# A change to a kernel

A Trainium2 kernel in raw Bass. Each change is traced through the code before it is run; then its result is given, and at the end why.

## The inputs

From the reference program:

~~~python
kernel_name = 'mk_perceiver_d1_seqx_r4_9c2898'
~~~

The reference program's inputs, by name, type and shape:

~~~text
x: float32 [16, 64, 1024]
ctx_4096: float32 [16, 1024, 1024]
L0_xattn_x1_scale: float32 [1]
L0_xattn_x1_zp: float32 [1]
L0_xattn_x2_scale: float32 [1]
L0_xattn_x2_zp: float32 [1]
L0_attn_Wqkv: float32 [1024, 1088]
L0_attn_Wo: float32 [1024, 1024]
L0_ffn_weight: float32 [1024, 1024]
L0_ffn_bias: float32 [1024]
L0_ffn_gate_w: float32 [8, 1024]
L0_ffn_in_channel_scale: float32 [8, 1024]
L0_ffn_out_channel_scale: float32 [8, 1024]
~~~

## The kernel

This version passes the check below. Parts that the changes do not touch are left out, as marked.

~~~python
from contextlib import ExitStack
import numpy as np
import concourse.bass as bass
from concourse import mybir
F32 = mybir.dt.float32
F16 = mybir.dt.float16
BF16 = mybir.dt.bfloat16
U8 = mybir.dt.uint8
FP8 = mybir.dt.float8e4
I16 = mybir.dt.int16
I32 = mybir.dt.int32
ALU = mybir.AluOpType
ACT = mybir.ActivationFunctionType
AX = mybir.AxisListType
P = 128
B, S, H = 16, 64, 1024
TILES = B * S // P
NH, D = 32, 32
NQKV = NH * D + 2 * D
KT = H // P
E = 8
HALF = 512
# ... lines 23 to 25 left out
C_W, C_LN, C_ATT, C_XS = 256.0, 1024.0, 16.0, 16.0
# ... lines 27 to 29 left out
XBUFS = 4
# ... lines 31 to 44 left out
class Step:
    def __init__(self, i):
        self.i = i
        self.next, self.front, self.middle = i + 1 < TILES, 0 <= i < TILES, 1 <= i <= TILES
        self.back = i >= 2
    def is_step(self, *steps):
        return self.i in steps
    def use(self, name):
        return TURNS[name, self.i - (name not in ("T10", "T11", "Tk")) + 2 * (name == "T0")]
    def bank(self, name):
        return self.use(name) % 2
    def turn(self, name):
        return self.use(name) // 2
# ... lines 58 to 75 left out
        self.e, self.sem, self.n = e, sem, 0
# ... lines 77 to 88 left out
def build(nc, x, context, wqkv, wo, w_t, bias, quant_in, small_in, scales_in, alibi, out):
    ctx = ExitStack()
    with ctx:
        def sb(name, shape, dt):
            return ctx.enter_context(nc.sbuf_tensor(name, shape, dt))
        def sem(name):
            return ctx.enter_context(nc.semaphore(name))
# ... lines 96 to 98 left out
        sgn = sb("sgn", [P, KT, H], FP8)
# ... lines 100 to 108 left out
        insc, outsc = scales[:, 0, :], scales[:, 1, :]
# ... lines 110 to 124 left out
        X = [sb(f"X{k}", [P, H], F32) for k in range(XBUFS)]
        XL = sb("XL", [P, H], F32)
# ... lines 127 to 130 left out
        XS = [sb(f"XS_{p}", [P, KT, P], F16) for p in ("hi", "lo")]
        ln2T = sb("ln2T", [P, KT, P], F32)
# ... lines 133 to 139 left out
        tok = sb("tok", [P, H], F32)
        st = [sb(f"st{k}", [P, 2, 6], F32) for k in range(3)]
        small = sb("small", [P, 21], F32)
        mv = [small[:, 2 * k:2 * k + 2] for k in range(3)]
        rstd = [small[:, 6 + 2 * k:8 + 2 * k] for k in range(3)]
# ... lines 145 to 150 left out
        rT = sb("rT", [4 * E, P], F16)
        C = ctx.enter_context(nc.psum_tensor("C", [P, 2, HALF], F32))
        T = ctx.enter_context(nc.psum_tensor("T", [P, 2, HALF], F32))
        R = ctx.enter_context(nc.psum_tensor("R", [P, 4, HALF], F32))
# ... lines 155 to 161 left out
        s_lw = [sem(f"s_lw{k}") for k in range(KT)]
        s_x = [sem(f"s_x{k}") for k in range(2)]
        s_scales = sem("s_scales")
        s_out = sem("s_out")
# ... lines 166 to 172 left out
        s_rstd = [sem(f"s_rstd{k}") for k in range(3)]
# ... lines 174 to 180 left out
        s_T1 = sem("s_T1")
# ... lines 182 to 186 left out
        s_v = sem("s_v")
# ... lines 188 to 200 left out
        s_Ta = sem("s_Ta")
# ... lines 202 to 204 left out
        s_xl2 = sem("s_xl2")
        s_x2b = sem("s_x2b")
        s_T2 = sem("s_T2")
# ... lines 208 to 212 left out
        s_is = sem("s_is")
        s_xs = sem("s_xs")
        s_xshi = sem("s_xshi")
        s_os = sem("s_os")
        s_ose = sem("s_ose")
# ... lines 218 to 223 stand in the diff
        s_pool = sem("s_pool")
        x_v = x.rearrange("b s h -> (b s) h").rearrange("(t p) h -> t p h", p=P)
        out_v = out.rearrange("b s h -> (b s) h").rearrange("(t p) h -> t p h", p=P)
        ctx_v = context.rearrange("b (k p) n -> b p k n", p=P)
        wqkv_v = wqkv.rearrange("(k p) n -> p k n", p=P)
# ... lines 229 to 232 left out
        def weight_uses(kind):
            return uses(1, ITEMS - 1) + {"wo": 1, "ffn": 2}[kind]
        def weight_piece(k):
            return ring[:, k, :].rearrange("p (k n) -> p k n", k=2)
        def subtract_max(e, t, h, b):
            rows = Pr[:, b, h * HALF:(h + 1) * HALF].rearrange("p (g k) -> p g k", k=S)
            e.wait_ge(s_mx, t * 4 + 2 * h + b + 1)
            e.tensor_tensor(rows, rows, mx[:, b, 8 * h:8 * h + 8].unsqueeze(2).broadcast_to([P, 8, S]),
                            ALU.subtract).then_inc(s_sub[b], 1)
        def ln1_out(s):
            return tok if s.is_step(2) else XL
        def attT_half(part, h):
            return attT[part][:, 4 * h:4 * h + 4, :].rearrange("p g (b t) -> p b g t", b=2)
        scales_raw = [X[2 + k][0:4 * E, :] for k in range(2)]
        def project_to(m, n):
# ... lines 248 to 253 stand in the diff
        @block.sync
        def _(e):
            def load_piece(slot, use, dst, src):
                at_least(e, s_rf[slot], use)
# ... lines 258 to 270 left out
            def first_half(s):
# ... lines 272 to 274 left out
                if s.is_step(0):
                    e.dma_start(X[1][:, :], x_v[1]).then_inc(s_x[1], 16)
# ... lines 277 to 288 left out
                if s.is_step(0):
                    for k in range(KT):
                        e.dma_start(wqkv_raw[k], wqkv_v[:, k, :]).then_inc(s_lw[k], 16)
                if s.is_step(1):
                    for k in range(KT // 2):
                        load_piece(k, weight_uses("wo"), weight_piece(k), wo_v[:, 2 * k:2 * k + 2, :])
                    for k in range(KT // 2):
                        load_piece(k, weight_uses("ffn"), weight_piece(k), wt_v[:, 2 * k:2 * k + 2, :])
# ... lines 297 to 303 stand in the diff
            chain = Chain(e, s_pool)
            link = chain.link
            e.memset(rs[:, 3:4], 0.0).then_inc(s_warm, 1)
            e.memset(bfill[:, BRING * H // 2:], BASE_PAIR).then_inc(s_fill, 1)
# ... lines 308 to 319 left out
            def inv_std(k, t):
                e.wait_ge(s_st[k], t + 1)
                link(e.tensor_tensor(rstd[k][:, 0:1], mv[k][:, 1:2], consts[:, 1:2], ALU.add))
                e.tensor_tensor(rstd[k][:, 1:2], rstd[k][:, 0:1], consts[:, 0:1], ALU.pow)\
                    .then_inc(s_rstd[k], 1)
            def with_row_sum(t):
                e.wait_ge(s_row, t + 1)
                x_t = X[t % XBUFS]
                e.tensor_tensor(x_t[:, :], x_t[:, :], rowsum[:, 1:2].broadcast_to([P, H]), ALU.add)\
                    .then_inc(s_xc, 1)
# ... lines 330 to 336 stand in the diff
                cols, x_t = slice(n * HALF, (n + 1) * HALF), X[t % XBUFS]
                e.wait_ge(s_fe, t * 2 + n + 1)
                if n == 0:
                    e.wait_ge(s_x2b, t + 1)
                e.tensor_tensor(x_t[:, cols], x_t[:, cols], XL[:, cols], ALU.add).then_inc(s_y, 1)
            def entry():
                inv_std(0, 0)
                with_row_sum(0)
                inv_std(0, 1)
                with_row_sum(1)
            def step_1():
                subtract_max(e, 0, 0, 1)
                subtract_max(e, 0, 1, 1)
                inv_std(1, 1)
                inv_std(0, 2)
                subtract_max(e, 1, 0, 1)
                subtract_max(e, 1, 1, 1)
                inv_std(0, 3)
                inv_std(2, 0)
                with_row_sum(2)
                with_bias(0)
                with_row_sum(3)
                inv_std(2, 1)
# ... lines 360 to 369 stand in the diff
                    subtract_max(e, s.i - 1, 1, 1)
                total(s.i - 2, 0)
                total(s.i - 2, 1)
            def second_half(s):
                if s.is_step(-1):
# ... lines 375 to 381 stand in the diff
                if s.next and not s.is_step(2):
                    inv_std(0, s.i + 1)
                if s.middle:
                    if not s.is_step(2):
                        inv_std(2, s.i - 1)
                    with_bias(s.i - 1)
# ... lines 388 to 391 left out
        def _(e):
            def hi_part(dst, src, scale, done):
                e.activation(dst, src, ACT.Identity, scale=scale).then_inc(done, 1)
            def load_x(t):
                if t < XBUFS:
                    e.wait_ge(s_prep, 3)
                else:
                    e.wait_ge(s_out, 16 * (t - XBUFS + 1))
                e.dma_start(X[t % XBUFS][:, :], x_v[t]).then_inc(s_x[t % 2], 16)
# ... lines 401 to 411 left out
            def wo_hi(k):
                e.wait_ge(s_ld[k], (weight_uses("wo") + 1) * 16)
                if k == 0:
                    e.wait_ge(s_wlo, KT)
                e.activation(Wo[0][:, 2 * k:2 * k + 2, :], weight_piece(k), ACT.Identity, scale=C_W)\
                    .then_inc(s_whi, 1)
            def sign(k):
                e.wait_ge(s_ld[k], (weight_uses("ffn") + 1) * 16)
                e.activation(sgn[:, 2 * k:2 * k + 2, :], weight_piece(k), ACT.Sign, scale=1.0,
                             saturate=False).then_inc(s_rf[k], 1)
            def exp(s, h, b):
                m = s.i - 1
                cols = slice(h * HALF, (h + 1) * HALF)
                e.wait_ge(s_sub[b], m * 2 + h + 1)
                e.activation(Pr[:, b, cols], Pr[:, b, cols], ACT.Exp).then_inc(s_exp, 1)
            def outscale_copy(s):
# ... lines 428 to 433 stand in the diff
                t = s.i - 2
                e.wait_ge(s_y, t * 2 + 2)
                e.dma_start(out_v[t:t + 1].rearrange("o p h -> (o p) h"), X[t % XBUFS][:, :])\
                    .then_inc(s_out, 16)
            def pt_hi(s, h, b):
                n = (s.i - 1) * 4 + 2 * h + b
                e.wait_ge(s_PT, n + 1)
                at_least(e, s_pv, n - 1)
                hi_part(PT[0][:, b, :], T[:, s.bank(f"PT{h}{b}"), :], 1.0, s_pthi)
            def ta_hi(s, h):
                m = s.i - 1
                e.wait_ge(s_Ta, m * 2 + h + 1)
                at_least(e, s_wo, m * 2)
                e.activation(attT_half(0, h), T[:, s.bank(f"Ta{h}"), :]
                             .rearrange("p (b g t) -> p b g t", b=2, t=S),
                             ACT.Identity, scale=C_ATT).then_inc(s_tahi, 1)
            def t1_hi(s, c):
                e.wait_ge(s_T1, s.i * 2 + c + 1)
# ... lines 452 to 461 left out
            def v_copy(s):
# ... lines 463 to 465 left out
                for b in range(2):
                    for h in range(2):
                        last = e.activation(hi[h * S:(h + 1) * S, b, h * D:(h + 1) * D],
                                            C[b * S:(b + 1) * S, 0, D:2 * D], ACT.Identity, scale=dq)
                last.then_inc(s_vhi, 1)
            def t2_copy(s, c):
                m = s.i - 1
                e.wait_ge(s_T2, m * 2 + c + 1)
                hi_part(ln2T[:, 4 * c:4 * c + 4, :].rearrange("p k t -> p (k t)"),
                        T[:, s.bank(f"T2{c}"), :], 1.0, s_free[s.bank(f"T2{c}")])
# ... lines 476 to 480 left out
            def k_hi(s):
# ... lines 482 to 485 left out
                for j in range(2):
                    last = e.activation(kbd[0][:, :, j * S:(j + 1) * S],
                                        T[:, s.bank("Tk"), 0:P].rearrange("p (b k) -> p b k", b=2),
                                        ACT.Identity, scale=pair_sb[:, j:j + 1])
                last.then_inc(s_khi, 1)
# ... lines 491 to 496 left out
            def router_exp(s):
                m = s.i - 1
                e.wait_ge(s_nmx, m + 1)
                e.activation(rt[:, E:2 * E], rt[:, 0:E], ACT.Exp, bias=rs[:, 0:1]).then_inc(s_rexp, 1)
            def rt_copy(s):
                m = s.i - 1
                e.wait_ge(s_rT, m + 1)
                at_least(e, s_os, m)
                hi_part(rT[:, :], T[0:4 * E, s.bank("rT"), :].bitcast(F16)[:, 0:P], 1.0,
                        s_free[s.bank("rT")])
            def xs_hi(s, c):
                m = s.i - 1
                e.wait_ge(s_xs, m * 2 + c + 1)
# ... lines 510 to 512 left out
            e.dma_start(X[0][:, :], x_v[0]).then_inc(s_x[0], 16)
# ... lines 514 to 544 left out
            def step_1(s, ahead):
# ... lines 546 to 589 left out
                router_exp(s)
                ta_hi(ahead, 1)
                conv(2, 4)
                rt_copy(s)
                conv(2, 5)
                xs_hi(s, 0)
                xs_hi(s, 1)
                conv(2, 6)
                conv(2, 7)
# ... lines 599 to 607 stand in the diff
                if b:
                    outscale_copy(s)
                if m:
                    exp(s, 0, 0)
                    exp(s, 0, 1)
                    pt_hi(s, 0, 0)
                    pt_hi(s, 0, 1)
            def second_half(s):
                if s.is_step(-1):
                    return entry()
                if s.is_step(0):
# ... lines 619 to 624 stand in the diff
                if m and not s.is_step(2):
                    exp(s, 1, 0)
                    exp(s, 1, 1)
                    pt_hi(s, 1, 0)
                    pt_hi(s, 1, 1)
                if f and not s.is_step(2):
                    conv(s.i, 7)
                if m and not s.is_step(2):
                    ta_hi(s, 0)
                    ta_hi(s, 1)
# ... lines 635 to 673 left out
        def _(e):
            chain = Chain(e, s_dve)
            link = chain.link
            def lo_part(dst, src, hi, scale, done):
                if scale == 1.0:
                    e.tensor_tensor(dst, src, hi, ALU.subtract).then_inc(done, 1)
                else:
                    e.scalar_tensor_tensor(dst, src, scale, hi, ALU.mult, ALU.subtract)\
                        .then_inc(done, 1)
            e.memset(bfill[:, 0:BRING * H // 2], BASE_PAIR).then_inc(s_fill, 1)
# ... lines 684 to 686 left out
            e.tensor_tensor(qS12, qS1, qS2, ALU.mult).then_inc(s_prep, 1)
# ... lines 688 to 705 left out
            def wo_lo(k):
                e.wait_ge(s_whi, KT + k + 1)
                hi, lo = (w[:, 2 * k:2 * k + 2, :] for w in Wo)
                lo_part(lo, weight_piece(k), hi, C_W, s_rf[k])
            def scales_by_part():
                e.wait_ge(s_const, 16)
                e.wait_ge(s_scales, 32)
                for k in range(2):
                    part, raw = scales[:, k, :], scales_raw[k]
                    link(e.tensor_copy(part, raw))
                    link(e.tensor_scalar(part, part, sign_sb, None, ALU.mult))
                    last = e.scalar_tensor_tensor(part, raw, lower_sb, part, ALU.mult, ALU.add)
                    if k == 0:
                        link(last)
                last.then_inc(s_prep, 1)
            def half_stats(k, src, h):
                link(e.bn_stats(st[k][:, h, :], src[:, h * HALF:(h + 1) * HALF]))
            def stats(k, src, halves=(0, 1)):
# ... lines 724 to 726 left out
                e.bn_aggr(mv[k][:, :], st[k][:, :, :].rearrange("p a s -> p (a s)")).then_inc(s_st[k], 1)
            def norm(k, t, dst, src, ins_done):
                e.wait_ge(s_rstd[k], t + 1)
# ... lines 730 to 732 left out
            def norm0(t, rows, between=lambda: None):
                if rows is XL:
                    e.wait_ge(s_T2, (t - 2) * 2)
                else:
                    at_least(e, s_Ta, (t - 1) * 2)
                e.wait_ge(s_rstd[0], t + 1)
# ... lines 739 to 756 left out
            def x1(s):
# ... lines 758 to 760 left out
                e.scalar_tensor_tensor(src[:, :], C[:, :, :].rearrange("p a n -> p (a n)"), qS12,
                                       src[:, :], ALU.mult, ALU.add).then_inc(s_x1, 1)
                e.wait_ge(s_x1, s.i + 1)
                stats(1, src)
            def norm1(s):
                if s.is_step(2):
                    e.wait_ge(s_Ta, 4)
                elif s.back:
                    e.wait_ge(s_y, (s.i - 1) * 2)
                norm(1, s.i, ln1_out(s), X[s.i % XBUFS], lambda ins: ins.then_inc(s_xl1, 1))
# ... lines 771 to 776 left out
            def v_lo(s):
                e.wait_ge(s_vhi, s.i + 1)
                hi, lo = vbd[s.i % 2]
                for b in range(2):
                    for h in range(2):
                        at = (slice(h * S, (h + 1) * S), b, slice(h * D, (h + 1) * D))
                        last = e.scalar_tensor_tensor(lo[at], C[b * S:(b + 1) * S, 0, D:2 * D],
                                                      1.0 / (C_W * C_LN), hi[at],
                                                      ALU.mult, ALU.subtract)
                last.then_inc(s_v, 1)
# ... lines 787 to 790 left out
            def k_lo(s):
                bank = s.bank("Tk")
                e.wait_ge(s_khi, s.i + 1)
                for j in range(2):
                    at = (slice(None), slice(None), slice(j * S, (j + 1) * S))
                    last = e.scalar_tensor_tensor(kbd[1][at], T[:, bank, 0:P]
# ... lines 797 to 799 left out
                last.then_inc(s_free[bank], 1)
            def scores_in(t, h, b):
# ... lines 802 to 805 left out
                cols = slice(h * HALF, (h + 1) * HALF)
                e.scalar_tensor_tensor(Pr[:, b, cols], R[:, 2 * b + h, :], SCALE, alibi_sb[:, cols],
                                       ALU.mult, ALU.add).then_inc(s_stt, 1)
            def row_max(t, h, b):
                e.wait_ge(s_stt, t * 4 + 2 * h + b + 1)
                e.tensor_reduce(mx[:, b, 8 * h:8 * h + 8], Pr[:, b, h * HALF:(h + 1) * HALF]
                                .rearrange("p (g k) -> p g k", k=S), AX.X, ALU.max).then_inc(s_mx, 1)
            def pt_lo(s, h, b):
                bank = s.bank(f"PT{h}{b}")
                e.wait_ge(s_pthi, (s.i - 1) * 4 + 2 * h + b + 1)
                lo_part(PT[1][:, b, :], T[:, bank, :], PT[0][:, b, :], 1.0, s_free[bank])
            def attn_rows(s, h, b):
                n = (s.i - 1) * 4 + 2 * h + b
                e.wait_ge(s_pv, n + 1)
                at_least(e, s_an, n)
                u = R[:, 2 * b + h, 0:4 * UNITS].rearrange("p (u w) -> p u w", w=UNITS)
                link(e.reciprocal(rcp[:, :, :], u[:, :, 2 * D:UNITS]))
                o = tok[:, (2 * b + h) * 256:(2 * b + h + 1) * 256]
                e.tensor_tensor(o.rearrange("p (u h d) -> p u h d", u=4, h=2),
                                u[:, :, 0:2 * D].rearrange("p u (h d) -> p u h d", h=2),
                                rcp[:, :, :].unsqueeze(3).broadcast_to([P, 4, 2, D]),
                                ALU.mult).then_inc(s_an, 1)
            def ta_lo(s, h):
                bank = s.bank(f"Ta{h}")
                e.wait_ge(s_tahi, (s.i - 1) * 2 + h + 1)
                for b in range(2):
                    last = e.scalar_tensor_tensor(
                        attT_half(1, h)[:, b, :, :],
                        T[:, bank, b * 256:(b + 1) * 256].rearrange("p (g t) -> p g t", t=S),
                        C_ATT, attT_half(0, h)[:, b, :, :], ALU.mult, ALU.subtract)
                last.then_inc(s_free[bank], 1)
            def x2(s, n):
                m = s.i - 1
                x_m = X[m % XBUFS]
                e.wait_ge(s_wo, m * 2 + n + 1)
                cols = slice(n * HALF, (n + 1) * HALF)
                e.scalar_tensor_tensor(x_m[:, cols], project_to(m, n), 1.0 / (C_W * C_ATT), x_m[:, cols],
                                       ALU.mult, ALU.add).then_inc(s_x2, 1)
                e.wait_ge(s_x2, m * 2 + n + 1)
                if n == 0:
# ... lines 846 to 857 stand in the diff
            def router_max(s):
                m, bank = s.i - 1, s.bank("rl")
                e.wait_ge(s_rl, m + 1)
                e.tensor_copy(rt[:, 0:E], T[:, bank, 0:E]).then_inc(s_free[bank], 1)
                e.wait_ge(s_free[bank], s.turn("rl") + 1)
                e.tensor_reduce(rs[:, 0:1], rt[:, 0:E], AX.X, ALU.max, negate=True).then_inc(s_nmx, 1)
            def router_probs(s):
                m = s.i - 1
                e.wait_ge(s_rexp, m + 1)
                link(e.tensor_reduce(rs[:, 1:2], rt[:, E:2 * E], AX.X, ALU.add))
                link(e.reciprocal(rs[:, 2:3], rs[:, 1:2]))
                link(e.tensor_scalar(rt[:, 2 * E:3 * E], rt[:, E:2 * E], rs[:, 2:3], None, ALU.mult))
                at_least(e, s_rT, m)
                r2 = rt[:, 2 * E:3 * E].unsqueeze(1).broadcast_to([P, 2, E])
                link(e.tensor_copy(rstack[:, 0:2, :], r2))
                e.tensor_tensor(rstack[:, 2:4, :], r2, rstack[:, 0:2, :], ALU.subtract)\
                    .then_inc(s_rst, 1)
            def xs(s, c):
                m, bank, sl = s.i - 1, s.bank(f"is{c}"), slice(4 * c, 4 * c + 4)
                e.wait_ge(s_is, m * 2 + c + 1)
                rows = ln2T[:, sl, :].rearrange("p k t -> p (k t)")
                e.scalar_tensor_tensor(rows, T[:, bank, :], C_XS, rows, ALU.mult, ALU.mult)\
                    .then_inc(s_xs, 1)
            def xs_lo(s, c):
                m, bank, sl = s.i - 1, s.bank(f"is{c}"), slice(4 * c, 4 * c + 4)
                e.wait_ge(s_xshi, m * 2 + c + 1)
                lo_part(XS[1][:, sl, :], ln2T[:, sl, :], XS[0][:, sl, :], 1.0, s_free[bank])
            def result(s, n):
                t = s.i - 2
# ... lines 887 to 893 stand in the diff
                scores_in(m, 0, 1)
                row_max(m, 0, 0)
                subtract_max(e, m, 0, 0)
            def softmax_rest(m):
                scores_in(m, 1, 0)
                row_max(m, 0, 1)
                scores_in(m, 1, 1)
# ... lines 901 to 909 stand in the diff
                if m:
                    pt_lo(s, 0, 0)
                    pt_lo(s, 0, 1)
                if b:
                    result(s, 0)
                if m:
                    attn_rows(s, 0, 0)
                    attn_rows(s, 0, 1)
                    pt_lo(s, 1, 0)
                    pt_lo(s, 1, 1)
# ... lines 920 to 943 left out
            def step_1(s, ahead):
# ... lines 945 to 996 left out
                result(ahead, 0)
                t1_lo(ahead, 0)
                t1_lo(ahead, 1)
                result(ahead, 1)
            def second_half(s):
                f, m, n = s.front, s.middle, s.next
                if s.is_step(-1):
                    return entry()
                if s.is_step(0):
# ... lines 1006 to 1011 stand in the diff
                    ta_lo(s, 1)
                if f and not s.is_step(2):
                    norm1(s)
                if n and not s.is_step(2):
                    stats0(s.i + 1)
                if m and not s.is_step(2):
                    x2(s, 0)
# ... lines 1019 to 1058 left out
        def _(e):
# ... lines 1060 to 1063 left out
            low, high = range(KT // 2), range(KT // 2, KT)
            def k_low(ks):
                return ks[0] == 0
            def bank_for(s, name):
                bank = s.bank(name)
                at_least(e, s_free[bank], s.turn(name))
                return bank
            def emptied(s, name):
                e.wait_ge(s_free[s.bank(name)], s.turn(name) + 1)
# ... lines 1073 to 1076 left out
            def t0(s):
                bank = bank_for(s, "T0")
                e.wait_ge(s_a, s.i + 2)
                for k in range(KT):
                    at = slice(k * P, (k + 1) * P)
                    last = e.transpose(T[:, bank, :].bitcast(F16)[:, at], a16[:, at], ident_h[:, :])
                last.then_inc(s_T0, 1)
            def context(t, pair, s=None):
# ... lines 1085 to 1102 left out
                def rows(k):
# ... lines 1104 to 1109 left out
                products(1, rows(1), False, pair == 3).then_inc(s_ctx, 1)
            def transposes(s, name, blocks, done):
                bank = bank_for(s, name)
                for n, src in enumerate(blocks):
                    last = e.transpose(T[:, bank, n * P:(n + 1) * P], src, ident[:, :])
                last.then_inc(done, 1)
# ... lines 1116 to 1120 left out
            def kv(s, ks=range(KT)):
# ... lines 1122 to 1125 left out
                for k in ks:
                    if s.is_step(0):
                        e.wait_ge(s_wlo, k + 1)
                    last = split_product(C[:, 0, 0:2 * D], [t[:, k, :] for t in T16],
                                         [w[:, k, H:NQKV] for w in Wqkv], k == 0, k == KT - 1)
                if ks[-1] == KT - 1:
                    last.then_inc(s_kv, 1)
            def query(s, n, ks=range(KT)):
                if n == 0 and k_low(ks):
                    if s.is_step(1):
                        e.wait_ge(s_k, 2)
                        e.wait_ge(s_v, 2)
                    else:
                        at_least(e, s_an, s.i * 4)
                if s.is_step(2) and k_low(ks):
                    e.wait_ge(s_fe, n + 1)
                for k in ks:
                    rows = [t[:, k, :].rearrange("p (b t) -> p b t", b=2) for t in T16]
                    for g in range(4):
                        dst = query_to(s.i, n).rearrange("p (b g t) -> p g b t", b=2, t=S)[:, g]
                        at = (4 * n + g) * P
# ... lines 1147 to 1150 left out
                        last = e.matmul(dst, lo, rows[0], start=False, stop=k == KT - 1,
                                        skip_group_check=True)
                if ks[-1] == KT - 1:
                    last.then_inc(s_qT, 1)
# ... lines 1155 to 1157 left out
            def scores(s, b):
# ... lines 1159 to 1165 left out
                for pair in range(4):
                    for x, y in ((0, 0), (0, 1), (1, 0)):
                        for r in range(2):
                            rows = slice(64 * r, 64 * r + 64)
                            lhs = qT[x][rows, b, 2 * pair:2 * pair + 2, :].rearrange("p g t -> p (g t)")
                            last = e.matmul(R[:, 2 * b + r, pair * P:(pair + 1) * P], lhs,
                                            kbd[y][rows, b, :], start=x + y == 0, stop=x == 1)
                last.then_inc(s_sc, 1)
            def pt(s, h, b):
                m = s.i - 1
                e.wait_ge(s_exp, m * 4 + 2 * h + b + 1)
                if h == 0 and b == 1:
                    e.wait_ge(s_stt, m * 4 + 4)
                at = 4 * h * P
                transposes(s, f"PT{h}{b}", [Pr[:, b, at + n * P:at + (n + 1) * P] for n in range(4)],
                           s_PT)
            def pv(s, h, b):
                m = s.i - 1
                emptied(s, f"PT{h}{b}")
                if h == 0 and b == 0:
                    e.wait_ge(s_v, m + 1)
                    if m > 1:
# ... lines 1188 to 1194 stand in the diff
                    lhs = [p[:, b, n * P:(n + 1) * P] for p in PT]
                    last = split_product(dst, lhs, [v[:, b, :] for v in vbd[m % 2]], True, True)
                last.then_inc(s_pv, 1)
            def ta(s, h):
                e.wait_ge(s_an, (s.i - 1) * 4 + 2 * h + 2)
                transposes(s, f"Ta{h}", [tok[:, b * HALF + n * P:b * HALF + (n + 1) * P]
                                         for b in range(2) for n in (2 * h, 2 * h + 1)], s_Ta)
            def project(s, n, ks):
                if k_low(ks) and n == 0:
                    emptied(s, "Ta0")
                if k_low(ks) and s.is_step(1):
                    e.wait_ge(s_qlo, 3 + n)
                if k_low(ks) and n == 1:
                    e.wait_ge(s_an, (s.i - 1) * 4 + 3)
                if not k_low(ks) and n == 0:
                    emptied(s, "Ta1")
                for k in ks:
                    if s.is_step(1) and n == 0:
                        e.wait_ge(s_rf[k // 2], weight_uses("wo") + 1)
                    last = split_product(project_to(s.i - 1, n), [t[:, k, :] for t in attT],
                                         [w[:, k, n * HALF:(n + 1) * HALF] for w in Wo],
                                         k == 0, k == KT - 1)
                if k == KT - 1:
# ... lines 1218 to 1232 stand in the diff
            def router_t(s):
                bank = bank_for(s, "rT")
                e.wait_ge(s_rst, s.i)
                e.transpose(T[0:4 * E, bank, :].bitcast(F16)[:, 0:P],
                            rstack[:, :, :].rearrange("p a e -> p (a e)"), ident_h[:, :])\
                    .then_inc(s_rT, 1)
            def inscale(s, c):
                bank = bank_for(s, f"is{c}")
                if c == 0:
                    emptied(s, "rT")
                    if s.is_step(1):
                        e.wait_ge(s_prep, 3)
                for k in range(4):
                    at = (4 * c + k) * P
                    last = e.matmul(T[:, bank, k * P:(k + 1) * P], insc[:, at:at + P], rT[:, :],
# ... lines 1248 to 1254 stand in the diff
                elif s.middle:
                    e.wait_ge(s_stt, (s.i - 1) * 4 + 2 + n)
                elif n == 0:
                    e.wait_ge(s_x2, TILES * 2)
                ins = e.matmul(R[:, n, :], rT[:, :], outsc[:, n * HALF:(n + 1) * HALF],
                               start=True, stop=True)
# ... lines 1261 to 1273 stand in the diff
                context(0, 1)
            def step_0(s):
                context(0, 2)
                t0(s)
                context(0, 3)
                t1(s)
                for k in range(KT):
                    kv(s, [k])
                    query(s, 0, [k])
                    if k < KT - 2:
# ... lines 1284 to 1290 left out
            def step_1(s, ahead):
# ... lines 1292 to 1337 left out
                project(ahead, 0, high)
                project(ahead, 1, high)
                context(2, 3)
                outscale(ahead, 0)
                ffn(ahead, 0, low)
                outscale(ahead, 1)
                ffn(ahead, 0, high)
                ffn(ahead, 1, low)
                t1(ahead)
# ... lines 1347 to 1353 stand in the diff
                if b:
                    outscale(s, 0)
                    ffn(s, 0, low)
                    outscale(s, 1)
                    ffn(s, 0, high)
                if m:
                    pt(s, 0, 0)
                    pt(s, 0, 1)
                if b:
                    ffn(s, 1, low)
# ... lines 1364 to 1376 left out
                if m:
                    project(s, 0, low)
                    ta(s, 1)
                    project(s, 1, low)
                    project(s, 0, high)
            def second_half(s):
                f, m, n = s.front, s.middle, s.next
                if s.is_step(-1):
                    return entry(s)
                if s.is_step(0):
# ... lines 1387 to 1392 stand in the diff
                    project(s, 1, high)
                if f:
                    kv(s)
                    query(s, 0)
                if m:
                    t2(s)
                if f:
                    query(s, 1, low[:1])
                    tk(s)
                    query(s, 1, low[1:])
# ... lines 1403 to 1424 left out
def small_table(gate_w):
    t = np.zeros((P, 4 + KT * E), np.float32)
    rows = np.arange(P)
# ... lines 1428 to 1454 left out
~~~

## The check

Each version is built for the chip and then run in the instruction-level simulator with its race detector on. The run must end, and the outputs must be finite and agree with the reference within bounds. A version can fail by a data race, a semaphore race, a deadlock, NaN or inf, wrong values, a read of memory that it has not written, or a refusal by the build. The simulator fills memory that was never written with NaN and refuses most reads of bytes that still belong to an earlier tile.

## Change 1, to the kernel above

~~~diff
--- before.py
+++ after.py
@@ -218,6 +218,8 @@
         s_ffn = sem("s_ffn")
         s_fe = sem("s_fe")
         s_y = sem("s_y")
+        s_xslo = sem("s_xslo")
+        s_end = sem("s_end")
         s_free = [sem(f"s_free{k}") for k in range(2)]
         s_dve = sem("s_dve")
         s_step = sem("s_step")
@@ -248,6 +250,13 @@
             return C[:, 1 - n, :] if m == 0 else R[:, n, :]
         def query_to(i, n):
             return C[:, n, :] if i == 1 else R[:, 2 + n, :]
+        def ffn_to(t, n):
+            return C[:, n, :] if t == TILES - 2 else R[:, 2 + n, :]
+        last_sums = (R[:, 2, :], C[:, 0, 0:HALF // 2], C[:, 1, 0:HALF // 2])
+        last_cols = (slice(0, HALF), slice(HALF, 3 * HALF // 2), slice(3 * HALF // 2, H))
+        last_rows = (slice(0, 2), slice(2, 4), slice(4, KT))
+        def last_scales(c):
+            return R[:, 3, :] if c == 2 else T[:, Step(TILES).bank(f"is{c}"), 0:HALF // 2]
         def queries_at(i, n):
             return 2 * i + 1 + (1 - n if i == 1 else n)
         block = ctx.enter_context(nc.Block())
@@ -297,7 +306,16 @@
                     e.dma_start(bias_sb[:, :], bias.rearrange("(o n) -> o n", o=1)
                                 .broadcast_to([P, H])).then_inc(s_bias, 16)
             run_steps(first_half, lambda s: None)
-            e.wait_ge(s_out, 16 * TILES)
+            def store(t, cols):
+                e.dma_start(out_v[t, :, cols], X[t % XBUFS][:, cols]).then_inc(s_out, 16)
+            e.wait_ge(s_y, (TILES - 1) * 2)
+            store(TILES - 2, slice(0, H))
+            for n in range(2):
+                e.wait_ge(s_y, (TILES - 1) * 2 + n + 1)
+                store(TILES - 1, last_cols[n])
+            e.wait_ge(s_end, 1)
+            store(TILES - 1, last_cols[2])
+            e.wait_ge(s_out, 16 * (TILES + 2))
         dq = 1.0 / (C_W * C_LN)
         @block.gpsimd
         def _(e):
@@ -330,7 +348,7 @@
             def with_bias(m):
                 if m == 0:
                     e.wait_ge(s_bias, 16)
-                e.wait_ge(s_xl2, m + 1)
+                e.wait_ge(s_xl2, m + 1 + (m == TILES - 1))
                 x_m = X[m % XBUFS]
                 e.tensor_tensor(x_m[:, :], x_m[:, :], bias_sb[:, :], ALU.add).then_inc(s_x2b, 1)
             def total(t, n):
@@ -360,10 +378,24 @@
                 inv_std(1, 2)
                 total(0, 0)
                 total(0, 1)
+            def tail(t):
+                subtract_max(e, t, 0, 1)
+                subtract_max(e, t, 1, 1)
+                total(t - 1, 0)
+                inv_std(2, t)
+                with_bias(t)
+                total(t - 1, 1)
+                x_t = X[t % XBUFS]
+                for n in range(2):
+                    cols = last_cols[n]
+                    e.wait_ge(s_fe, t * 2 + n + 1)
+                    e.tensor_tensor(x_t[:, cols], x_t[:, cols], XL[:, cols], ALU.add).then_inc(s_y, 1)
             def first_half(s):
                 if s.is_step(1):
                     return step_1()
-                if s.i < 3:
+                if s.is_step(TILES):
+                    return tail(TILES - 1)
+                if s.i < 3 or s.i > TILES:
                     return
                 if s.middle:
                     subtract_max(e, s.i - 1, 0, 1)
@@ -375,7 +407,7 @@
                     return entry()
                 if s.is_step(0):
                     return inv_std(1, 0)
-                if s.is_step(1):
+                if s.is_step(1) or s.i >= TILES:
                     return
                 if s.front and not s.is_step(2):
                     inv_std(1, s.i)
@@ -428,6 +460,8 @@
                 t = s.i - 2
                 e.wait_ge(s_os, t + 1)
                 e.wait_ge(s_T2, t * 2 + 2)
+                if t == TILES - 1:
+                    e.wait_ge(s_y, t * 2)
                 e.activation(XL[:, :], R[:, 0:2, :].rearrange("p a n -> p (a n)"), ACT.Identity)\
                     .then_inc(s_ose, 1)
             def store(s):
@@ -599,9 +633,32 @@
                 conv(3, 0)
                 outscale_copy(ahead)
                 conv(3, 1)
+            def tail(s, last):
+                exp(s, 0, 0)
+                outscale_copy(s)
+                pt_hi(s, 0, 0)
+                exp(s, 0, 1)
+                exp(s, 1, 0)
+                pt_hi(s, 0, 1)
+                exp(s, 1, 1)
+                pt_hi(s, 1, 0)
+                pt_hi(s, 1, 1)
+                ta_hi(s, 0)
+                ta_hi(s, 1)
+                t2_copy(s, 0)
+                t2_copy(s, 1)
+                router_exp(s)
+                rt_copy(s)
+                e.wait_ge(s_ffn, (TILES - 1) * 2)
+                for c, rows in enumerate(last_rows):
+                    e.wait_ge(s_xs, (TILES - 1) * 2 + c + 1)
+                    hi_part(XS[0][:, rows, :], ln2T[:, rows, :], 1.0, s_xshi)
+                outscale_copy(last)
             def first_half(s):
                 f, m, b = s.front, s.middle, s.back
-                if s.i < 3:
+                if s.is_step(TILES):
+                    return tail(s, Step(TILES + 1))
+                if s.i < 3 or s.i > TILES:
                     return
                 if f:
                     conv(s.i, 6)
@@ -619,6 +676,8 @@
                     return step_0(s)
                 if s.is_step(1):
                     return step_1(s, Step(2))
+                if s.i >= TILES:
+                    return
                 f, m, b, n = s.front, s.middle, s.back, s.next
                 if n and not s.is_step(2):
                     load_x(s.i + 1)
@@ -846,12 +905,16 @@
                     half_stats(2, x_m, 0)
                 else:
                     stats(2, x_m, (1,))
+            def last_norm2(m):
+                e.wait_ge(s_Ta, TILES * 2)
+                e.wait_ge(s_rstd[2], m + 1)
+                for n in range(2):
+                    cols = slice(n * HALF, (n + 1) * HALF)
+                    e.tensor_scalar(tok[:, cols], X[m % XBUFS][:, cols], mv[2][:, 0:1],
+                                    rstd[2][:, 1:2], ALU.subtract, ALU.mult).then_inc(s_xl2, 1)
             def norm2(s):
                 m = s.i - 1
-                if s.front:
-                    e.wait_ge(s_T1, s.i * 2 + 2)
-                else:
-                    e.wait_ge(s_T2, m * 2)
+                e.wait_ge(s_T1, s.i * 2 + 2)
                 if s.is_step(2):
                     e.wait_ge(s_y, 2)
                 norm(2, m, XL, X[m % XBUFS], lambda ins: ins.then_inc(s_xl2, 1))
@@ -887,7 +950,21 @@
                 cols = slice(n * HALF, (n + 1) * HALF)
                 e.wait_ge(s_ose, t + 1)
                 e.wait_ge(s_ffn, t * 2 + n + 1)
-                e.scalar_tensor_tensor(XL[:, cols], R[:, 2 + n, :], 1.0 / C_XS, XL[:, cols],
+                e.scalar_tensor_tensor(XL[:, cols], ffn_to(t, n), 1.0 / C_XS, XL[:, cols],
+                                       ALU.mult, ALU.mult).then_inc(s_fe, 1)
+            def last_xs(c):
+                e.wait_ge(s_is, (TILES - 1) * 2 + c + 1)
+                rows = ln2T[:, last_rows[c], :].rearrange("p k t -> p (k t)")
+                e.scalar_tensor_tensor(rows, last_scales(c), C_XS, rows, ALU.mult, ALU.mult)                    .then_inc(s_xs, 1)
+            def last_xs_lo(c):
+                e.wait_ge(s_xshi, (TILES - 1) * 2 + c + 1)
+                rows = last_rows[c]
+                lo_part(XS[1][:, rows, :], ln2T[:, rows, :], XS[0][:, rows, :], 1.0, s_xslo)
+            def last_result(n):
+                cols = last_cols[n]
+                e.wait_ge(s_ose, TILES)
+                e.wait_ge(s_ffn, (TILES - 1) * 2 + n + 1)
+                e.scalar_tensor_tensor(XL[:, cols], last_sums[n], 1.0 / C_XS, XL[:, cols],
                                        ALU.mult, ALU.mult).then_inc(s_fe, 1)
             def softmax_in(m):
                 scores_in(m, 0, 0)
@@ -901,9 +978,43 @@
                 row_max(m, 1, 0)
                 subtract_max(e, m, 1, 0)
                 row_max(m, 1, 1)
+            def tail(s):
+                t = TILES - 1
+                softmax_rest(t)
+                pt_lo(s, 0, 0)
+                result(s, 0)
+                pt_lo(s, 0, 1)
+                attn_rows(s, 0, 0)
+                pt_lo(s, 1, 0)
+                attn_rows(s, 0, 1)
+                pt_lo(s, 1, 1)
+                attn_rows(s, 1, 0)
+                ta_lo(s, 0)
+                attn_rows(s, 1, 1)
+                ta_lo(s, 1)
+                x2(s, 0)
+                x2(s, 1)
+                last_norm2(t)
+                router_max(s)
+                router_probs(s)
+                result(s, 1)
+                last_xs(0)
+                last_xs(1)
+                last_xs_lo(0)
+                last_xs(2)
+                last_xs_lo(1)
+                last_xs_lo(2)
+                for n in range(3):
+                    last_result(n)
+                x_t, cols = X[t % XBUFS], last_cols[2]
+                e.wait_ge(s_fe, t * 2 + 3)
+                e.wait_ge(s_x2b, TILES)
+                e.tensor_tensor(x_t[:, cols], x_t[:, cols], XL[:, cols], ALU.add).then_inc(s_end, 1)
             def first_half(s):
                 f, m, b = s.front, s.middle, s.back
-                if s.i < 3:
+                if s.is_step(TILES):
+                    return tail(s)
+                if s.i < 3 or s.i > TILES:
                     return
                 if m:
                     softmax_rest(s.i - 1)
@@ -1006,6 +1117,8 @@
                     return step_0(s)
                 if s.is_step(1):
                     return step_1(s, Step(2))
+                if s.i >= TILES:
+                    return
                 if f and not s.is_step(2):
                     x1(s)
                 if m and not s.is_step(2):
@@ -1188,7 +1301,7 @@
                         e.wait_ge(s_ose, m)
                     else:
                         e.wait_ge(s_stt, m * 4 + 4)
-                if b == 1 and m > 1:
+                if b == 1 and 1 < m < TILES - 1:
                     e.wait_ge(s_fe, (m - 1) * 2 + h + 1)
                 for n in range(4):
                     dst = R[:, 2 * b + h, n * UNITS:(n + 1) * UNITS]
@@ -1218,15 +1331,19 @@
                     last.then_inc(s_wo, 1)
             def t2(s):
                 m = s.i - 1
+                rows = tok if m == TILES - 1 else XL
                 e.wait_ge(s_xl2, m + 1)
                 for c in range(2):
-                    transposes(s, f"T2{c}", [XL[:, k * P:(k + 1) * P] for k in range(4 * c, 4 * c + 4)],
+                    if c == 1 and m == TILES - 1:
+                        e.wait_ge(s_xl2, m + 2)
+                    transposes(s, f"T2{c}", [rows[:, k * P:(k + 1) * P] for k in range(4 * c, 4 * c + 4)],
                                s_T2)
             def router(s):
                 bank = bank_for(s, "rl")
                 emptied(s, "T20")
-                emptied(s, "T21")
                 for k in range(KT):
+                    if k == KT // 2:
+                        emptied(s, "T21")
                     last = e.matmul(T[:, bank, 0:E], ln2T[:, k, :], gate_sb[:, k, :],
                                     start=k == 0, stop=k == KT - 1)
                 last.then_inc(s_rl, 1)
@@ -1248,7 +1365,8 @@
                                     start=True, stop=True)
                 last.then_inc(s_is, 1)
             def outscale(s, n):
-                emptied(Step(s.i - 1), f"is{n}")
+                if s.i <= TILES:
+                    emptied(Step(s.i - 1), f"is{n}")
                 if s.is_step(2):
                     e.wait_ge(s_x2, 3 + n)
                     e.wait_ge(s_an, 8)
@@ -1261,13 +1379,74 @@
                 if n == 1:
                     ins.then_inc(s_os, 1)
             def ffn(s, n, ks):
+                if s.i == TILES and n == 0:
+                    emptied(Step(s.i - 1), "is0" if k_low(ks) else "is1")
+                    e.wait_ge(s_v, TILES)
                 for k in ks:
                     for part in range(2):
-                        last = e.matmul(R[:, 2 + n, :], XS[part][:, k, :],
+                        last = e.matmul(ffn_to(s.i - 2, n), XS[part][:, k, :],
                                         sgn[:, k, n * HALF:(n + 1) * HALF],
                                         start=k == 0 and part == 0, stop=k == KT - 1 and part == 1)
                 if k == KT - 1:
                     last.then_inc(s_ffn, 1)
+            def last_inscale(s, c):
+                if c < 2:
+                    bank_for(s, f"is{c}")
+                if c == 0:
+                    emptied(s, "rT")
+                rows = last_rows[c]
+                for k in range(rows.start, rows.stop):
+                    at = (k - rows.start) * P
+                    last = e.matmul(last_scales(c)[:, at:at + P], insc[:, k * P:(k + 1) * P],
+                                    rT[:, :], start=True, stop=True)
+                last.then_inc(s_is, 1)
+            def last_ffn(n, chunks):
+                cols = last_cols[n]
+                if n > 0 and chunks[0] == 0:
+                    e.wait_ge(s_fe, (TILES - 2) * 2 + n)
+                for c in chunks:
+                    e.wait_ge(s_xslo, c + 1)
+                    for k in range(last_rows[c].start, last_rows[c].stop):
+                        for part in range(2):
+                            last = e.matmul(last_sums[n], XS[part][:, k, :], sgn[:, k, cols],
+                                            start=k == 0 and part == 0, stop=k == KT - 1 and part == 1)
+                if k == KT - 1:
+                    last.then_inc(s_ffn, 1)
+            def tail(s, last):
+                ffn(s, 0, low)
+                ffn(s, 0, high)
+                outscale(s, 0)
+                outscale(s, 1)
+                pt(s, 0, 0)
+                ffn(s, 1, low[:2])
+                pt(s, 0, 1)
+                pv(s, 0, 0)
+                pt(s, 1, 0)
+                pv(s, 0, 1)
+                pt(s, 1, 1)
+                ta(s, 0)
+                pv(s, 1, 0)
+                pv(s, 1, 1)
+                ffn(s, 1, low[2:])
+                project(s, 0, low)
+                ta(s, 1)
+                project(s, 0, high)
+                project(s, 1, low)
+                project(s, 1, high)
+                ffn(s, 1, high[:2])
+                t2(s)
+                ffn(s, 1, high[2:3])
+                router(s)
+                ffn(s, 1, high[3:])
+                router_t(s)
+                for c in range(3):
+                    last_inscale(s, c)
+                outscale(last, 0)
+                outscale(last, 1)
+                for n in range(3):
+                    last_ffn(n, [0])
+                for n in range(3):
+                    last_ffn(n, [1, 2])
             def entry(s):
                 t0(s)
                 context(0, 0, s)
@@ -1347,7 +1526,9 @@
                 ffn(ahead, 1, high)
             def first_half(s):
                 f, m, b = s.front, s.middle, s.back
-                if s.i < 3:
+                if s.is_step(TILES):
+                    return tail(s, Step(TILES + 1))
+                if s.i < 3 or s.i > TILES:
                     return
                 if f:
                     context(s.i, 2)
@@ -1387,6 +1568,8 @@
                     return step_0(s)
                 if s.is_step(1):
                     return step_1(s, Step(2))
+                if s.i >= TILES:
+                    return
                 if f and not s.is_step(2):
                     t1(s)
                 if m and not s.is_step(2):
~~~

### Trace

1. Hunks in order.
- Semaphores `s_xslo`, `s_end` added.
- Helpers: `ffn_to`, `last_sums` (R2, half of C0, half of C1), `last_cols`, `last_rows`, `last_scales` (both T banks, R3).
- Sync: stores tiles 6 and 7 itself, final wait `16 * (TILES + 2)`.
- Pool: `with_bias` wait on `s_xl2`, new `tail`, later halves cut.
- ACT: extra `s_y` wait in `outscale_copy`, new `tail`, cuts.
- DVE: `last_norm2` into tok, `norm2` simplified, `ffn_to` in `result`, `last_xs`, `last_xs_lo`, `last_result`, `tail`, cuts.
- PE: `pv` wait narrowed, `t2` source, `router` wait moved, `outscale` and `ffn` waits, `last_inscale`, `last_ffn`, `tail`, cuts.

2. Sizes. TILES = 1024 // 128 = 8, so the tail runs at step 8 (m = 7, t = 6), with `Step(9)` for t = 7. Tile 7 lives in X[3], tile 6 in X[2]. T, C and R fill 2 + 2 + 4 = 8 banks and nothing grows.

3. Stores. ACT's steps through 7 can cover t = 0..5; its call site is left out. Sync adds one store for tile 6 and three for tile 7: 6 + 4 = 10 = TILES + 2, 160 in all. Could a sync store satisfy `load_x(7)`'s wait of 64? Sync first needs `s_y` 14, which depends on tail work following tile 7's load. No.

4. Pool counters. `s_xl2` gets 7 from `norm2` for m = 0..6, then 2 from `last_norm2`: 9. `with_bias(7)` waits 7 + 1 + 1 = 9, so both halves of X[3] are read before it is rewritten. `s_y` reaches 14 at `total(6, 1)`, then 15 and 16, matching sync. The last quarter is signalled by `s_end`.

5. Does Pool's tail read X[3] with no wait on `with_bias(7)`? `total` has `e.wait_ge(s_x2b, t + 1)`; the new loop has only `e.wait_ge(s_fe, t * 2 + n + 1)`. Following `s_fe` 15 back: `last_result(0)` waits `s_ose` 8; ACT's `outscale_copy(last)` waits `s_y` 14; that is `total(6, 1)`, issued on Pool after `with_bias(7)`. The Trainium skill's GPSIMD page says each core starts the next instruction after finishing its share, and an instruction completes when all eight cores are done. Completion of `total(6, 1)` therefore implies completion of `with_bias(7)`. The chain orders the accesses. DVE's final add waits `s_x2b` 8 directly.

6. XL. `outscale_copy` for t = 6 waits `s_T2` 14, so the transposes of XL are done. For t = 7 the added `s_y` 14 covers Pool's reads of tile 6's result. `last_norm2` uses tok, after `s_Ta` 16, all transposes of tok. `t2` reads tok columns 0:512 after `s_xl2` 8 and 512:1024 after 9. No overlap is left open.

7. `ffn(8, 0)` into C0. K and V of tile 7 stood in C[:,0,0:64]; `e.wait_ge(s_v, TILES)` waits for `v_lo(7)`, which itself follows `s_vhi`. The K reader's lines are left out. C1's last printed reader is `x1(7)`, before V. XS is covered by `emptied` of is0 for the low half and is1 for the high half.

8. R banks. `outscale(8, n)` waits `s_stt` 30 and 31. Score reads are counted R0 = 29, R2 = 30, R1 = 31, R3 = 32, so R0 and R1 are free. Is the dropped `s_fe` wait in `pv` needed at m = 7? Tile 6's result is now in C, and R3's scores are covered by `pt(0, 1)`, which waits `s_stt` 32 before either b = 1 product. It is not needed. `pv(0, 0)` has a printed branch `e.wait_ge(s_ose, m)`; the start of its condition is left out, and this change does not alter it.

9. Attention order. PE: pt00, pt01, pv00, pt10, pv01, pt11, ta0, pv10, pv11. DVE: pt_lo00, result0, pt_lo01, attn00, pt_lo10, attn01, pt_lo11, attn10, ta_lo0, attn11, ta_lo1. `pt_hi(1, 0)` needs `s_pv` 29 (pv00), `pt_hi(1, 1)` needs 30 (pv01): both issued earlier on PE. `ta(0)` needs `s_an` 30 (attn01), which needs pv01. `ta(1)` needs 32, after pv11. ACT's pt_hi00 before exp(0,1) needs only pt00. No cycle appears.

10. Projection. R0 low follows `emptied(Ta0)`, R0 high follows `emptied(Ta1)`, and R1 waits `s_an` 31, the read of R1. `s_wo` becomes 15 for n = 0 and 16 for n = 1, as `x2` expects.

11. FFN of tile 6, n = 1, is split into k = 0,1; 2,3; 4,5; 6; 7. The matmuls between write T and R only. The PSUM page says a first matmul clears bits in its own bank, so C1's partial sum survives. `s_ffn` reaches 14 at k = 7, before `router_t`. DVE's `result(s, 1)` follows `router_probs`; no cycle.

12. Router. `emptied(s, "T21")` at k = 4 precedes the first read of ln2T rows 4..7. Rows 0..3 are covered by T20. `bank_for` still protects the destination.

13. Last scales. Chunks of 2, 2 and 4 blocks give 256, 256 and 512 columns; T slices and R3 match. is0's bank waits through `bank_for`, is1's follows `emptied(rT)`. The table of turns is left out, but the printed step-8 T order matches the names used. R3 was last read by `attn_rows(1, 1)`, before `s_rst` 8 on DVE. Nobody increments `s_free` for tile 7's scales, and `outscale(last)` skips that wait via `if s.i <= TILES`.

14. XS chunks. `s_is`, `s_xs` and `s_xshi` start at 14 and end at 17, with waits 15, 16, 17. ACT waits `s_ffn` 14 before rewriting XS[0]; DVE rewrites XS[1] after `s_xshi`. PE waits `s_xslo` 1, 2, 3, issued in that order. DVE's order xs0, xs1, lo0, xs2, lo1, lo2 meets ACT's order.

15. Last sums. R2 is free after attn01. C0 waits `s_fe` 13, C1 waits 14, both reads of tile 6's sums. Three groups sit in three banks. `s_ffn` 15, 16, 17 come only at k = 7. `outscale(9, 0)` waits `s_x2` 16, so R0 and R1 were read. `last_result` multiplies XL written under `s_ose` 8. DVE's final add waits its own `s_fe` 17. Columns 0:512, 512:768 and 768:1024 cover the row.

16. Weighing. The riskiest access is Pool's X[3] read in step 5, closed by the added `e.wait_ge(s_y, t * 2)` together with Pool's completion order. The other counters, banks and queue orders close. What remains is the left-out turn table and K read, plus how strictly the detector treats the Pool chain. The forecast is a pass.

Verdict before the run: it passes the check (chance of passing: 86 in 100).

### Result

The version passed the check. It also gave the right result on a Trainium2 chip.

## Why change 1 passed

A near version failed with a data race:

~~~text
RaceCondition: Single-core race (core 0)
READ(XS_hi) without proper synchronization with prior op WRITE(XS_hi) which is Activation instruction #301, but this READ is only synchronized with Activation instructions through #300.
Prior Instruction I-1201 : ACT Activation wait:S[s_ffn]>=12 out=[dt.float16@XS_hi_set:[[1024, 128], [1, 512]]] in=[dt.float32@ln2T_set:[[1024, 128], [1, 512]], 0, 1, 0] func=ActivationFunctionType.Identity  update:S[s_xshi]++1
[cut]
~~~

From that version to this one:

~~~diff
--- before.py
+++ after.py
@@ -255,6 +255,7 @@
         last_sums = (R[:, 2, :], C[:, 0, 0:HALF // 2], C[:, 1, 0:HALF // 2])
         last_cols = (slice(0, HALF), slice(HALF, 3 * HALF // 2), slice(3 * HALF // 2, H))
-        def last_rows(c):
-            return slice(2 * c, 2 * c + 2)
+        last_rows = (slice(0, 2), slice(2, 4), slice(4, KT))
+        def last_scales(c):
+            return R[:, 3, :] if c == 2 else T[:, Step(TILES).bank(f"is{c}"), 0:HALF // 2]
         def queries_at(i, n):
             return 2 * i + 1 + (1 - n if i == 1 else n)
@@ -650,7 +651,7 @@
                 rt_copy(s)
                 e.wait_ge(s_ffn, (TILES - 1) * 2)
-                for c in range(4):
+                for c, rows in enumerate(last_rows):
                     e.wait_ge(s_xs, (TILES - 1) * 2 + c + 1)
-                    hi_part(XS[0][:, last_rows(c), :], ln2T[:, last_rows(c), :], 1.0, s_xshi)
+                    hi_part(XS[0][:, rows, :], ln2T[:, rows, :], 1.0, s_xshi)
                 outscale_copy(last)
             def first_half(s):
@@ -953,14 +954,11 @@
                                        ALU.mult, ALU.mult).then_inc(s_fe, 1)
             def last_xs(c):
-                t, bank = TILES - 1, Step(TILES).bank(f"is{c // 2}")
-                e.wait_ge(s_is, t * 2 + c + 1)
-                rows = ln2T[:, last_rows(c), :].rearrange("p k t -> p (k t)")
-                at = c % 2 * HALF // 2
-                e.scalar_tensor_tensor(rows, T[:, bank, at:at + HALF // 2], C_XS, rows,
-                                       ALU.mult, ALU.mult).then_inc(s_xs, 1)
+                e.wait_ge(s_is, (TILES - 1) * 2 + c + 1)
+                rows = ln2T[:, last_rows[c], :].rearrange("p k t -> p (k t)")
+                e.scalar_tensor_tensor(rows, last_scales(c), C_XS, rows, ALU.mult, ALU.mult)                    .then_inc(s_xs, 1)
             def last_xs_lo(c):
                 e.wait_ge(s_xshi, (TILES - 1) * 2 + c + 1)
-                lo_part(XS[1][:, last_rows(c), :], ln2T[:, last_rows(c), :], XS[0][:, last_rows(c), :],
-                        1.0, s_xslo)
+                rows = last_rows[c]
+                lo_part(XS[1][:, rows, :], ln2T[:, rows, :], XS[0][:, rows, :], 1.0, s_xslo)
             def last_result(n):
                 cols = last_cols[n]
@@ -1006,7 +1004,5 @@
                 last_xs(2)
                 last_xs_lo(1)
-                last_xs(3)
                 last_xs_lo(2)
-                last_xs_lo(3)
                 for n in range(3):
                     last_result(n)
@@ -1384,5 +1380,6 @@
                     ins.then_inc(s_os, 1)
             def ffn(s, n, ks):
-                if s.i == TILES and k_low(ks):
+                if s.i == TILES and n == 0:
+                    emptied(Step(s.i - 1), "is0" if k_low(ks) else "is1")
                     e.wait_ge(s_v, TILES)
                 for k in ks:
@@ -1394,9 +1391,12 @@
                     last.then_inc(s_ffn, 1)
             def last_inscale(s, c):
-                bank = bank_for(s, f"is{c // 2}")
+                if c < 2:
+                    bank_for(s, f"is{c}")
                 if c == 0:
                     emptied(s, "rT")
-                for k in range(2 * c, 2 * c + 2):
-                    last = e.matmul(T[:, bank, k % 4 * P:(k % 4 + 1) * P], insc[:, k * P:(k + 1) * P],
+                rows = last_rows[c]
+                for k in range(rows.start, rows.stop):
+                    at = (k - rows.start) * P
+                    last = e.matmul(last_scales(c)[:, at:at + P], insc[:, k * P:(k + 1) * P],
                                     rT[:, :], start=True, stop=True)
                 last.then_inc(s_is, 1)
@@ -1407,5 +1407,5 @@
                 for c in chunks:
                     e.wait_ge(s_xslo, c + 1)
-                    for k in range(2 * c, 2 * c + 2):
+                    for k in range(last_rows[c].start, last_rows[c].stop):
                         for part in range(2):
                             last = e.matmul(last_sums[n], XS[part][:, k, :], sgn[:, k, cols],
@@ -1440,5 +1440,5 @@
                 ffn(s, 1, high[3:])
                 router_t(s)
-                for c in range(4):
+                for c in range(3):
                     last_inscale(s, c)
                 outscale(last, 0)
@@ -1447,5 +1447,5 @@
                     last_ffn(n, [0])
                 for n in range(3):
-                    last_ffn(n, [1, 2, 3])
+                    last_ffn(n, [1, 2])
             def entry(s):
                 t0(s)
~~~

The place that could break most easily is the start of PE's `tail`: `ffn(s, 0, low)` and `ffn(s, 0, high)` now come before `outscale(s, 0)`. Steady steps issue `outscale` first, and its `emptied(Step(s.i - 1), f"is{n}")` orders the XS writes before the products that read them.

The added lines in `ffn` restore this: for `s.i == TILES and n == 0` they wait `emptied(Step(s.i - 1), "is0" if k_low(ks) else "is1")`. That count is raised by `xs_lo`, which writes `XS[1]` after waiting `s_xshi`, so both parts of the half exist. The `n == 1` products follow on the same engine.

The near version waited only `s_v` there. Its message names a `WRITE(XS_hi)` of 512 columns with `S[s_ffn]>=12`, one half of tile 6, and a read synchronised one Activation instruction short. The reader is not printed; it is likely `ffn(s, 0, low)`, the first XS reader in the tail. As to ACT, `s_v` reaching 8 proves only that it had passed `v_copy`; the message shows that it did not cover the `xs_hi` write.

The deciding rule comes from code and message: a read of another engine's write needs a wait that implies that write's completion. The other differences (three chunks for four) do not touch tile 6's order. The chip run was right for this version; no chip run of the near version is shown.

The trace in hindsight. Step 7 decided it: it closed XS with `emptied` of is0 for the low half and is1 for the high half, the wait the near version lacked. Step 16 ranked Pool's X[3] access as riskiest, while the near run failed at XS.

One clause of step 8 is false: the condition of the `e.wait_ge(s_ose, m)` branch in `pv` is not left out, since `if m > 1:` is printed directly above it, inside `if h == 0 and b == 0:`. The slip does not change the verdict. The numbers recount: 10 stores, `s_xl2` 9, `s_y` 14, `s_stt` 30 and 31, `s_ffn` 14 then 17, `s_fe` 13, 14 and 17.

Steps 7 and 13 rested partly on left-out lines: the K reader and the turn table. The simulator pass settles these doubts, and the detector's view of the Pool chain in step 5, for the checker; the chip result was right too.

To carry over. When a tail moves a consumer ahead of a call that held its wait, list every buffer that wait covered, and check that the waits now ahead of the consumer imply each producer's completion, half by half.
